# A change to a kernel

A Trainium2 kernel in raw Bass. Each change is traced through the code before it is run; then its result is given, and at the end why.

## The inputs

From the reference program:

~~~python
kernel_name = 'mk_perceiver_d1_seqx_r4_3a2d67'
~~~

The reference program's inputs, by name, type and shape:

~~~text
x: float32 [64, 64, 256]
ctx_1024: float32 [64, 256, 256]
L0_xattn_Wq: float32 [256, 256]
L0_xattn_bq: float32 [256]
L0_xattn_Wk: float32 [256, 256]
L0_xattn_bk: float32 [256]
L0_xattn_Wv: float32 [256, 256]
L0_xattn_bv: float32 [256]
L0_xattn_Wo: float32 [256, 256]
L0_xattn_bo: float32 [256]
L0_attn_w_qkv: float32 [256, 768]
L0_attn_b_qkv: float32 [768]
L0_attn_w_out: float32 [256, 256]
L0_attn_b_out: float32 [256]
L0_ffn_w_gate: float32 [1024, 256]
L0_ffn_w_up: float32 [1024, 256]
L0_ffn_w_down: float32 [256, 1024]
~~~

## The kernel

This version passes the check below. Parts that the changes do not touch are left out, as marked.

~~~python
import concourse.bass as bass
from concourse import mybir
from collections import namedtuple
from contextlib import ExitStack
F32 = mybir.dt.float32
BF16 = mybir.dt.bfloat16
F32R = mybir.dt.float32r
ALU = mybir.AluOpType
ACT = mybir.ActivationFunctionType
AX = mybir.AxisListType
P = 128
L = 64
S = 256
D = 256
H = 16
E = D // H
KT = D // P
# ... lines 18 to 23 left out
def block_kernel(nc, x, ctx_t, wq, bq, wk, bk, wv, bv, wo, bo, w_qkv, b_qk, b_v2, w_out, b_out,
# ... lines 25 to 31 left out
    with ctx:
# ... lines 33 to 36 left out
        psum = ctx.enter_context(nc.psum_tensor("psum", [P, 8, 512], F32))
        bank = [psum[:, i, :] for i in range(8)]
# ... lines 39 to 141 left out
        w3_in = [sem(f"w3_in{i}") for i in range(3)]
        const_set = sem("const_set")
        def on_all(b):
            return b.rearrange("(a n) -> a n", a=1).to_broadcast([P, D])
        k_of = lambda w: w.rearrange("(k p) o -> p k o", p=P)
        SET_Q = [(wq_sb[:], k_of(wq)), (bq_sb[:], bq), (bk_sb[:], bk), (qm_sb[:], q_mask)]
        SET1 = [(bv_sb[:], on_all(bv)), (bo_sb[:], on_all(bo)), (hm_sb[:], h_mask),
                (wo_sb[:], k_of(wo))]
        SET2 = [(wqkv_sb[:], k_of(w_qkv)), (bqk_sb[:], b_qk),
                (bv2_sb[:], on_all(b_v2)), (wout_sb[:], k_of(w_out)),
                (bout_sb[:], on_all(b_out)), (qm4_sb[:], q_mask4),
                (ca_sb[:], causal)]
        SET3 = [(w_raw[0].rearrange("p (k n) -> p k n", k=KT), k_of(w_gate)),
                (w_raw[1].rearrange("p (k n) -> p k n", k=KT), k_of(w_up)),
                (w_raw[2].rearrange("p (k n) -> p k n", k=IT), k_of(w_down))]
        x_in = [sem(f"x_in{j}") for j in range(2)]
        c_in = [sem(f"c_in{s}") for s in range(2)]
        stats = sem("stats")
        rstd_done = sem("rstd_done")
        xn_done = sem("xn_done")
        xb_done = sem("xb_done")
        xt_mm = sem("xt_mm")
        xt_ev = sem("xt_ev")
        x1h_done = sem("x1h_done")
        x1l_done = sem("x1l_done")
        q_mm = sem("q_mm")
        qb_done = sem("qb_done")
        ch_done = sem("ch_done")
        cl_done = sem("cl_done")
        k_mm = sem("k_mm")
        k_ev = sem("k_ev")
        wh_split = sem("wh_split")
        wl_split = sem("wl_split")
        v_mm = sem("v_mm")
        v_ev = sem("v_ev")
        s_mm = sem("s_mm")
        max_done = sem("max_done")
        exp_done = sem("exp_done")
        inv_done = sem("inv_done")
        rm_done = sem("rm_done")
        r_mm = sem("r_mm")
        r_ev = sem("r_ev")
        t_mm = sem("t_mm")
        pt_dve = sem("pt_dve")
        pt_act = sem("pt_act")
        pv_mm = sem("pv_mm")
        op_done = sem("op_done")
        o_ev = sem("o_ev")
        oh2_done = sem("oh2_done")
        ol2_done = sem("ol2_done")
        y_mm = sem("y_mm")
        y_ev = sem("y_ev")
        kp, vp, op, mp = bank[0], bank[1], bank[2], bank[3]
        sp = bank[4:8]
        k_ps = kp.rearrange("p (m s) -> p m s", m=KT)
        v_ps = vp.rearrange("p (m s) -> p m s", m=2)
        o_ps = op[:, 0:KT * P].rearrange("p (m h q) -> p m h q", m=KT, h=2)
        r_ps = op[:, D:2 * D].rearrange("p (k t) -> p k t", k=KT)
        q_ps = mp.rearrange("p (m t) -> p m t", m=KT)
        y_ps = op[:, D:2 * D]
        x_first_ps = op[:, D:2 * D].rearrange("p (k t) -> p k t", k=KT)
        xt_ps = mp[:, 0:D].rearrange("p (k t) -> p k t", k=KT)
        half = lambda hb: slice(64 * hb, 64 * hb + 64)
        rows = lambda g: half(g % 2)
        LN1 = Norm(stats, rstd_done, xn_done)
        def pt_count(t, s, g):
            return (pt_act if g % 2 else pt_dve), t * 4 + s * 2 + g // 2 + 1
        def pe_xt(pe, t, to, n=None):
            pe.wait_ge(xn_done, t + 1)
            if n is not None:
                pe.wait_ge(qb_done, n * 4 + 4)
            for k in range(KT):
                last = nc.tensor.transpose(to[:, k, :], xn[:, k * P:(k + 1) * P], id_sb[:])
            last.then_inc(xt_mm, 1)
        def pe_q(pe, n):
            pe.wait_ge(x1l_done, n * 2 + 2)
            for m in range(KT):
                cols = slice(m * P, (m + 1) * P)
                for i, (w, x) in enumerate(((wqh, x1h), (wqh, x1l), (wql, x1h))):
                    for k in range(KT):
                        last = nc.tensor.matmul(q_ps[:, m, :], w[:, k, cols], x[:, k, :],
                                                start=i + k == 0, stop=i == 2 and k == KT - 1)
            last.then_inc(q_mm, 1)
        def pe_k(pe, t, s):
            b = t * 2 + s
            pe.wait_ge(ch_done, b + 1)
            pe.wait_ge(cl_done, b + 1)
            pe.wait_ge(k_ev, b)
            for m in range(KT):
                cols = slice(m * P, (m + 1) * P)
                for n, (w, c) in enumerate(((wkh, ch), (wkh, cl), (wkl, ch))):
                    for k in range(KT):
                        last = nc.tensor.matmul(k_ps[:, m, :], w[:, k, cols], c[s][:, k, :],
                                                start=n + k == 0, stop=n == 2 and k == KT - 1)
            last.then_inc(k_mm, 1)
        def pe_v(pe, t, s):
            b = t * 2 + s
            pe.wait_ge(ch_done, b + 1)
            pe.wait_ge(cl_done, b + 1)
            pe.wait_ge(v_ev, b)
            for kh in range(2):
                keys = slice(kh * P, (kh + 1) * P)
                for n, (c, w) in enumerate(((ch, wvh), (ch, wvl), (cl, wvh))):
                    for k in range(KT):
                        last = nc.tensor.matmul(v_ps[:, kh, :], c[s][:, k, keys], w[:, k, :],
                                                start=n + k == 0, stop=n == 2 and k == KT - 1)
            last.then_inc(v_mm, 1)
        def pe_scores(pe, t, s, n, j):
            b = t * 2 + s
            pe.wait_ge(k_ev, b + 1)
            for m in range(KT):
                pe.wait_ge(qb_done, n * 4 + 2 * m + 2)
                for c in range(4):
                    if m == 0 and (not isinstance(b, int) or b > 0):
                        moved, count = pt_count(t + s - 1, 1 - s, c)
                        pe.wait_ge(moved, count)
                    rows = slice(32 * c, 32 * c + 32)
                    last = nc.tensor.matmul(sp[c][:, m * S:(m + 1) * S],
                                            qb[m][rows, 2 * j + s, :, :].rearrange("p h q -> p (h q)"),
                                            k_sb[rows, m, :], start=True, stop=True)
                    if m == KT - 1:
                        last.then_inc(s_mm, 1)
# ... lines 264 to 271 stand in the diff
                                                   probs[:, 2 * g + u, kh * P:(kh + 1) * P], id_sb[:])
                last.then_inc(t_mm, 1)
        def pe_r(pe, t, s):
            b = t * 2 + s
            pe.wait_ge(rm_done, b + 1)
            if s == 0 and (not isinstance(t, int) or t > 0):
                pe.wait_ge(y_ev, t)
            for m in range(KT):
                last = nc.tensor.transpose(r_ps[:, m, :], rm[:, m, :], id_sb[:])
            last.then_inc(r_mm, 1)
        def pe_pv(pe, t, s, odd):
            b = t * 2 + s
            if s == 0:
                pe.wait_ge(r_ev, b + 1)
            pe.wait_ge(v_ev, b + 1)
            pe.wait_ge(op_done, b)
            pe.wait_ge(pt_dve, t * 4 + s * 2 + 2)
            pe.wait_ge(pt_act, t * 4 + s * 2 + 2)
            for m in range(KT):
                for kh in range(2):
                    for c in range(4):
                        j = 4 * m + c
                        last = nc.tensor.matmul(op[32 * c:32 * c + 32, m * P:(m + 1) * P],
                                                v_slot(s, odd)[:, kh, 32 * j:32 * j + 32],
                                                probsT[s][:, 2 * c + m, kh, :], start=kh == 0,
                                                stop=kh == 1)
            last.then_inc(pv_mm, 1)
        def pe_out(pe, t):
            pe.wait_ge(o_ev, t * 2 + 2)
            for k in range(KT):
                last = nc.tensor.matmul(y_ps, oT[:, k, :], wo_sb[:, k, :],
                                        start=k == 0, stop=k == KT - 1)
            last.then_inc(y_mm, 1)
        def dve_stats(v, ln, t, src, arrived=None):
            dve_mean(v, ln, t, src, arrived)
            dve_vare(v, ln, t)
        def dve_mean(v, ln, t, src, arrived=None):
            if arrived is not None:
                v.wait_ge(arrived[0], arrived[1])
            v.wait_ge(ln.stats, t * 3)
            v.wait_ge(ln.xn_done, t)
            nc.vector.bn_stats(stat[:], src).then_inc(ln.stats, 1)
            v.drain()
            nc.vector.bn_aggr(mv[:], stat[:]).then_inc(ln.stats, 1)
        def dve_vare(v, ln, t):
            v.wait_ge(ln.stats, t * 3 + 2)
            v.wait_ge(ln.rstd_done, t)
            nc.vector.tensor_scalar(vare[:], mv[:, 1:2], EPS, None, ALU.add).then_inc(ln.stats, 1)
        def dve_xn(v, ln, t, src, free, per_tile=1):
            v.wait_ge(ln.rstd_done, t + 1)
            v.wait_ge(free, t * per_tile)
            nc.vector.tensor_scalar(xn[:], src, mv[:, 0:1], rstd[:, 0:1],
                                    ALU.subtract, ALU.mult).then_inc(ln.xn_done, 1)
        def dve_v(v, t, s, odd):
            v.wait_ge(v_mm, t * 2 + s + 1)
            nc.vector.tensor_tensor(v_slot(s, odd)[:], v_ps, bv_sb[:].unsqueeze(1).to_broadcast([P, 2, D]),
                                    ALU.add).then_inc(v_ev, 1)
        def dve_k(v, t, s):
            v.wait_ge(k_mm, t * 2 + s + 1)
            nc.vector.tensor_tensor(k_sb[:], k_ps, bk_sb[:].unsqueeze(2).to_broadcast([P, KT, S]),
                                    ALU.add).then_inc(k_ev, 1)
        def dve_q(v, n):
            v.wait_ge(q_mm, n + 1)
            v.wait_ge(s_mm, n * 16)
            for m in range(KT):
                for h in range(2):
                    nc.vector.tensor_scalar(
                        qb[m][:, :, h, :], q_ps[:, m, :].rearrange("p (a q) -> p a q", a=4),
                        bq_sb[:, m:m + 1], qm_sb[:, h:h + 1], ALU.add,
                        ALU.mult).then_inc(qb_done, 1)
        def dve_pt(v, t, s, groups):
            b = t * 2 + s
            for g in groups:
                v.wait_ge(t_mm, b * 4 + g + 1)
                nc.vector.tensor_copy(probsT[s][:, 2 * g:2 * g + 2, :, :].rearrange("p a b c -> p (a b c)"),
                                      sp[g]).then_inc(pt_dve, 1)
        def dve_inverse(v, t, s):
            b = t * 2 + s
            v.wait_ge(exp_done, b * 8 + 8)
            v.wait_ge(rm_done, b)
# ... lines 352 to 377 left out
        def act_xt(a, t, n, j, turned):
            a.wait_ge(xt_mm, t + 1)
            a.wait_ge(x1l_done, t)
            nc.scalar.activation(xnT[:], turned, ACT.Copy).then_inc(xt_ev, 1)
            a.wait_ge(q_mm, n)
            nc.scalar.activation(x1h[:, :, j * P:(j + 1) * P], turned, ACT.Copy).then_inc(x1h_done, 1)
        def act_c(a, t, s):
            a.wait_ge(c_in[s], (t + 1) * 16)
            if not isinstance(t, int) or t > 0:
                a.wait_ge(v_mm, t * 2 + s - 1)
                a.wait_ge(k_mm, t * 2 + s - 1)
            nc.scalar.activation(ch[s][:], c_sb[s][:], ACT.Copy).then_inc(ch_done, 1)
# ... lines 390 to 401 left out
        def act_exp(a, t, s, before=None, groups=range(4)):
            b = t * 2 + s
            a.wait_ge(inv_done, b)
            for g in groups:
# ... lines 406 to 408 left out
                for u in range(2):
                    j = 2 * g + u
                    nc.scalar.activation(probs[:, j, :], sp[g][:, u * S:(u + 1) * S], ACT.Exp,
                                         bias=nmax[:, j:j + 1],
                                         accum_out=rsum[:, j:j + 1]).then_inc(exp_done, 1)
# ... lines 414 to 417 left out
        def pool_xl1(p, t, j):
            p.wait_ge(xt_ev, t + 1)
            p.wait_ge(x1h_done, t + 1)
            cols = slice(j * P, (j + 1) * P)
            nc.gpsimd.tensor_tensor(x1l[:, :, cols], xnT[:], x1h[:, :, cols].bitcast(F32),
                                    ALU.subtract).then_inc(x1l_done, 1)
# ... lines 424 to 427 left out
        def pool_c(p, t, s):
            p.wait_ge(ch_done, t * 2 + s + 1)
            nc.gpsimd.tensor_tensor(cl[s][:], c_sb[s][:], ch[s][:].bitcast(F32),
                                    ALU.subtract).then_inc(cl_done, 1)
# ... lines 432 to 629 left out
        both = s_both.rearrange("p (a b) -> p a b", b=L)
# ... lines 631 to 887 left out
                for k in range(KT):
                    last = nc.tensor.matmul(u_ps[n], xqT[:, k, :], wu_b[:, k, n * 512:(n + 1) * 512],
                                            start=k == 0, stop=k == KT - 1)
                last.then_inc(up_mm, 1)
        def pe_gate_up(pe, t):
            for n in range(2):
                pe_gate(pe, t, n)
            pe_up(pe, t)
        def pe_ht(pe, t, par):
            pe.wait_ge(hs_done, t + 1)
            pe.wait_ge(ht_ev, t * 2)
            for n in range(2):
                for c in range(4):
                    f = (4 * n + c) * P
                    last = nc.tensor.transpose(h_ps[n][:, c * P:(c + 1) * P], hq[par][:, f:f + P],
                                               id_sb[:])
                last.then_inc(ht_mm, 1)
        def pe_down(pe, t):
            pe.wait_ge(dn_done, t)
            if isinstance(t, int) and t == 0:
                pe.wait_ge(y2_ev, NT)
                pe.wait_ge(xh_done, NT)
            for k in range(IT):
                if k % 4 == 0:
                    pe.wait_ge(ht_ev, t * 2 + k // 4 + 1)
                last = nc.tensor.matmul(d_ps, hqT[:, k, :], wd_b[:, k, :],
                                        start=k == 0, stop=k == IT - 1)
            last.then_inc(down_mm, 1)
        with nc.Block() as block:
            @block.sync
            def _(sp_):
                sp_.dma_start(x_sb[0][:], x_v[0]).then_inc(x_in[0], 16)
                sp_.dma_start(c_sb[0][:], c_v[0, 0]).then_inc(c_in[0], 16)
                sp_.dma_start(x_sb[1][:], x_v[1]).then_inc(x_in[1], 16)
                sp_.dma_start(wv_sb[:], k_of(wv)).then_inc(wv_in, 16)
                sp_.dma_start(c_sb[1][:], c_v[0, 1]).then_inc(c_in[1], 16)
                for dst, src in SET1:
                    sp_.dma_start(dst, src).then_inc(w1_in, 16)
                def body(t, j, ahead2=True):
                    if ahead2:
                        sp_.wait_ge(xn_done, t + 1)
                        sp_.wait_ge(xb_done, t + 1)
                        sp_.dma_start(x_sb[j][:], x_v[bass.ds(t + 2, 1)].rearrange(
                            "a p d -> (a p) d")).then_inc(x_in[j], 16)
                    for s in range(2):
                        sp_.wait_ge(ch_done, t * 2 + s + 1)
                        sp_.wait_ge(cl_done, t * 2 + s + 1)
                        sp_.dma_start(c_sb[s][:], c_v[bass.ds(t + 1, 1), s].rearrange(
                            "a p k s -> (a p) k s")).then_inc(c_in[s], 16)
                body(0, 0)
                for i, (dst, src) in enumerate(SET3):
                    body(1 + i, (1 + i) % 2)
                    sp_.dma_start(dst, src).then_inc(w3_in[i], 16)
                for dst, src in SET2:
                    sp_.dma_start(dst, src).then_inc(w2_in, 16)
                with sp_.Fori(2, NT // 2 - 1) as n:
                    body(n * 2, 0)
                    body(n * 2 + 1, 1)
                body(NT - 2, 0, ahead2=False)
                with sp_.Fori(0, NT // 2) as n:
                    for par in range(2):
                        sp_.wait_ge(fin_done, n * 2 + par + 1)
                        sp_.dma_start(out_v[bass.ds(n * 2 + par, 1)].rearrange("a p d -> (a p) d"),
                                      y_sb[par][:]).then_inc(out_done[par], 16)
                for par in range(2):
                    sp_.wait_ge(out_done[par], 16 * (NT // 2))
            @block.tensor
            def _(pe):
                pe.wait_ge(const_set, 2)
                for i in range(8):
                    nc.tensor.matmul(sp[0][:, 0:P], ones[:], ones[:], start=True, stop=True)
                pe.wait_ge(id_in, 16)
                pe_xt(pe, 0, x_first_ps)
                for i in range(4):
                    nc.tensor.matmul(sp[0][:, 0:P], ones[:], ones[:], start=True, stop=True)
                pe.wait_ge(wl_split, 1)
                pe_k(pe, 0, 0)
                pe_xt(pe, 1, xt_ps)
                pe.wait_ge(wl_split, 2)
                pe_v(pe, 0, 0)
                pe.wait_ge(wl_split, 3)
                pe_q(pe, 0)
                pe_scores(pe, 0, 0, 0, 0)
# ... lines 971 to 977 stand in the diff
                        pe_out(pe, t - 1)
                    pe_scores(pe, t, 1, n, j)
                    pe_r(pe, t, 0)
                    if j == 1:
                        pe_q(pe, n + 1)
                    pe_k(pe, t + 1, 0)
# ... lines 984 to 989 stand in the diff
                    pe_pv(pe, t, 0, j)
                    pe_scores(pe, t + 1, 0, n + j, 1 - j)
                    pe_pv(pe, t, 1, j)
                    pe_r(pe, t, 1)
                body(0, 0, 0, first=True)
                pe.wait_ge(w1_in, 16 * len(SET1))
                body(1, 0, 1)
                with pe.Fori(1, 4) as n:
                    body(n * 2, n, 0)
                    body(n * 2 + 1, n, 1)
                body(8, 4, 0, wsum=True)
                body(9, 4, 1)
                with pe.Fori(5, NT // 2 - 1) as n:
                    body(n * 2, n, 0)
                    body(n * 2 + 1, n, 1)
                body(NT - 2, NT // 2 - 1, 0, ahead2=False)
                t = NT - 1
                pe_k(pe, t, 1)
                pe_v(pe, t, 1)
                pe_transpose(pe, t, 0)
                pe_out(pe, t - 1)
                pe.wait_ge(k_ev, 2 * NT)
                pe_xt2(pe, 0, x0_ps)
                pe_scores(pe, t, 1, NT // 2 - 1, 1)
                pe_r(pe, t, 0)
                pe_xt2(pe, 1, x0_ps)
                pe_pv(pe, t, 0, 1)
                pe.wait_ge(w2l_split, 4)
                pe.wait_ge(qb_done, 2 * NT)
                pe_k2(pe, 0, 0)
                pe_v2(pe, 0, 0, 0)
                pe_transpose(pe, t, 1)
                pe_q2(pe, 0, 0)
                pe.wait_ge(v2b_done, 1)
                pe_xt2(pe, 2, x0_ps)
                pe_pv(pe, t, 1, 1)
                pe_r(pe, t, 1)
                pe.wait_ge(xh_done, 3)
                pe_v2(pe, 1, 0, 1)
                pe.wait_ge(b_set, 2)
                pe_scores2(pe, 0, 0, 0, 0)
                pe.wait_ge(v2b_done, 2)
                pe_xt2(pe, 3, x0_ps)
                pe_out(pe, t)
                pe_k2(pe, 1, 1)
                pe_xt2(pe, 4, x0_ps)
                pe.wait_ge(xh_done, 5)
                pe.wait_ge(r_ev, 2 * NT)
                pe.wait_ge(y_ev, NT)
                def body2(t, n, i, first=False, ahead5=True, project=True, ahead2=True, ahead1=True):
                    here, there = i // 2, 1 - i // 2
                    if ahead1:
                        if i % 2:
                            pe_scores2(pe, t + 1, n + 1, there, 0)
                        else:
                            pe_scores2(pe, t + 1, n, here, 1)
                    pe_transpose2(pe, t)
                    if ahead5:
                        pe.wait_ge(v2b_done, t + 2)
                        pe_xt2(pe, t + 5, x0_ps)
                    pe_r2(pe, t)
                    if project:
                        if i % 2:
                            pe_k2(pe, n + 2, here)
                        else:
                            pe_q2(pe, n + 1, there)
                    if not first:
                        pe_out2(pe, t - 1)
                    if ahead2:
                        if ahead5:
                            pe.wait_ge(xh_done, t + 6)
                        pe_v2(pe, t + 2, there, i % 2)
                    pe_pv2(pe, t)
                for t in range(4):
                    body2(t, t // 2, t, first=t == 0)
                with pe.Fori(1, NT // 4 - 2) as q:
                    for i in range(4):
                        body2(q * 4 + i, q * 2 + i // 2, i)
                for t in range(NT - 8, NT - 2):
                    body2(t, t // 2, t % 4, ahead5=t + 5 < NT, project=t + 3 < NT,
                          ahead2=t + 2 < NT, ahead1=t + 1 < NT)
                t = NT - 2
                pe_scores2(pe, t + 1, t // 2, 1, 1)
                pe_transpose2(pe, t)
                pe_r2(pe, t)
                pe_out2(pe, t - 1)
                pe.wait_ge(pt2_ev, 2 * NT - 3)
                pe_xq(pe, 0)
                pe_pv2(pe, t)
                pe.wait_ge(wq_step, 36)
                pe.wait_ge(kk_ev, NT)
                pe.wait_ge(qq_ev, NT)
                pe_gate(pe, 0, 0)
                pe.wait_ge(v2b_done, NT)
                pe.wait_ge(xh_done, NT)
                pe_gate(pe, 0, 1)
                pe.wait_ge(sub_done, NT)
                pe_up(pe, 0)
                t = NT - 1
                pe_transpose2(pe, t)
                pe_out2(pe, t - 1)
# ... lines 1091 to 1096 left out
                def body(t, par, ahead2=True):
                    if ahead2:
                        pe_xq(pe, t + 2)
                    pe_ht(pe, t, par)
                    if ahead2:
                        pe_gate_up(pe, t + 2)
                    pe_down(pe, t)
# ... lines 1104 to 1108 left out
                body(NT - 2, 0, ahead2=False)
                body(NT - 1, 1, ahead2=False)
            @block.vector
            def _(v):
# ... lines 1113 to 1134 left out
                def body(t, n, j, first=False, scale=False, ahead2=True, ahead3=True):
                    if first:
                        dve_stats(v, LN1, t + 2, x_sb[j][:], (x_in[j], (n + 2) * 16))
                    if ahead2:
                        dve_xn(v, LN1, t + 2, x_sb[j][:], xt_mm)
                    dve_k(v, t, 1)
                    if not first:
                        dve_o(v, t - 1, 1)
                    dve_inverse(v, t, 0)
                    dve_pt(v, t, 0, (0, 2))
                    if not first:
                        dve_y(v, t - 1)
                    dve_v(v, t, 1, j)
                    dve_max(v, t, 1)
                    if j == 1:
                        dve_q(v, n + 1)
                    dve_k(v, t + 1, 0)
                    dve_v(v, t + 1, 0, 1 - j)
                    if scale:
                        dve_wscale(v)
                    dve_pt(v, t, 1, (0, 2))
                    dve_inverse(v, t, 1)
                    if ahead3 and j == 0:
                        dve_stats(v, LN1, t + 3, x_sb[1 - j][:], (x_in[1 - j], (n + 2 + j) * 16))
                    dve_o_prod(v, t, 0)
                    if ahead3 and j == 1:
                        dve_stats(v, LN1, t + 3, x_sb[1 - j][:], (x_in[1 - j], (n + 2 + j) * 16))
                    dve_max(v, t + 1, 0)
                    dve_o_sum(v, t, 0)
                body(0, 0, 0, first=True)
# ... lines 1165 to 1175 left out
                body(NT - 2, NT // 2 - 1, 0, ahead2=False, ahead3=False)
# ... lines 1177 to 1197 left out
                                        ALU.add).then_inc(b_set, 1)
                nc.vector.tensor_copy(ca_b[:], ca_sb[:].unsqueeze(1).to_broadcast([P, 8, L]))\
                  .then_inc(b_set, 1)
                dve_v2(v, 0, 0)
                dve_stats(v, LN2, 3, at(3))
                dve_inverse(v, t, 1)
                dve_pt(v, t, 1, (0, 2))
                dve_xn(v, LN2, 3, at(3), xt2_mm)
                dve_o(v, t, 1)
                dve_v2(v, 1, 1)
                dve_stats(v, LN2, 4, at(4))
                dve_max2(v, 0)
                v.wait_ge(wq_step, 36)
                dve_sub2(v, 0)
                dve_xn(v, LN2, 4, at(4), xt2_mm)
                dve_y(v, t)
                dve_stats(v, LN2, 5, at(5))
                dve_sum2(v, 0)
                dve_xn(v, LN2, 5, at(5), xt2_mm)
                def body2(t):
                    if t > 0:
                        dve_o2(v, t - 1)
                    if t + 1 < NT:
                        dve_max2(v, t + 1)
                        dve_sub2(v, t + 1)
                    if t + 6 < NT:
                        dve_stats(v, LN2, t + 6, at(t + 6))
                    if t > 0:
                        dve_y2(v, t - 1)
                    if t == NT - 6:
                        dve_mean(v, LN3, 0, at(0))
                    if t == NT - 5:
                        v.wait_ge(xt2_mm, NT)
                    if t in (NT - 5, NT - 3):
                        dve_xn(v, LN3, (t - NT + 5) // 2, at((t - NT + 5) // 2), xs_done)
                        dve_absmax_x(v, (t - NT + 5) // 2)
                    if t in (NT - 4, NT - 2):
                        dve_scale_x(v, (t - NT + 4) // 2)
                        dve_mean(v, LN3, (t - NT + 6) // 2, at((t - NT + 6) // 2))
                    if t + 1 < NT:
                        dve_sum2(v, t + 1)
                    if t + 6 < NT:
                        dve_xn(v, LN2, t + 6, at(t + 6), xt2_mm)
                    if t + 2 < NT:
                        dve_v2(v, t + 2, t % 2)
                for t in range(NT):
                    body2(t)
                dve_hid(v, 0, 0)
                def body(t, par):
                    if t == 1:
                        dve_y2(v, NT - 1)
                    dve_hmax(v, t, par)
                    dve_unit_h(v, t)
                    dve_scale_h(v, t)
                    if t + 2 < NT:
                        dve_absmax_x(v, t + 2)
                        dve_scale_x(v, t + 2)
                    if t + 3 < NT:
                        dve_mean(v, LN3, t + 3, at(t + 3))
                    if t == 0:
                        dve_o2(v, NT - 1)
                    if t + 1 < NT:
                        dve_hid(v, t + 1, 1 - par)
                for t in range(NT):
                    body(t, t % 2)
            @block.scalar
            def _(a):
                a.dma_start(id_sb[:], ident).then_inc(id_in, 16)
                a.dma_start(wk_sb[:], k_of(wk)).then_inc(wk_in, 16)
                for dst, src in SET_Q:
                    a.dma_start(dst, src).then_inc(wq_in, 16)
                act_c(a, 0, 0)
                a.wait_ge(wk_in, 16)
                nc.scalar.activation(wkh[:], wk_sb[:], ACT.Copy).then_inc(wh_split, 1)
                act_xt(a, 0, 0, 0, x_first_ps)
                a.wait_ge(wv_in, 16)
                nc.scalar.activation(wvh[:], wv_sb[:], ACT.Copy).then_inc(wh_split, 1)
                a.wait_ge(wq_in, 16 * len(SET_Q))
                nc.scalar.activation(wqh[:], wq_sb[:], ACT.Copy).then_inc(wh_split, 1)
                act_xt(a, 1, 0, 1, xt_ps)
# ... lines 1278 to 1284 stand in the diff
                    if pieces:
                        act_wabs(a, pieces[0])
                    if w2 is not None:
                        act_w2h(a, w2)
                    act_r(a, t, 0)
                    act_exp(a, t, 1)
                    act_pt(a, t, 1)
                    if first:
# ... lines 1293 to 1298 stand in the diff
                body(0, 0, 0, first=True)
                body(1, 0, 1)
                for i in range(6):
                    body(2 + i, 1 + i // 2, i % 2, (2 * i, 2 * i + 1))
                with a.Fori(4, 11) as n:
                    body(n * 2, n, 0)
                    body(n * 2 + 1, n, 1)
                for i in range(4):
                    body(22 + i, 11 + i // 2, i % 2, w2=i)
                with a.Fori(13, NT // 2 - 1) as n:
                    body(n * 2, n, 0)
                    body(n * 2 + 1, n, 1)
                body(NT - 2, NT // 2 - 1, 0, ahead2=False)
                t = NT - 1
                act_pt(a, t, 0)
                a.wait_ge(x1l_done, NT)
                a.wait_ge(v_mm, 2 * NT - 1)
                act_xt2(a, 0, 0, 0, x0_ps)
                act_r(a, t, 0)
                act_exp(a, t, 1, None, (0, 1))
                act_xt2(a, 1, 0, 1, x0_ps)
                act_exp(a, t, 1, None, (2, 3))
                a.wait_ge(cl_done, 2 * NT)
                act_k2(a, 0, 0)
                act_pt(a, t, 1)
                act_q2(a, 0, 0)
                a.wait_ge(k_mm, 2 * NT)
                a.wait_ge(v_mm, 2 * NT)
                act_xt2(a, 2, 1, 0, x0_ps)
                act_r(a, t, 1)
                act_xt2(a, 3, 1, 1, x0_ps)
                act_k2(a, 1, 1)
                act_exp2(a, 0)
                act_xt2(a, 4, 0, 0, x0_ps)
                a.wait_ge(const_set, 3)
                a.wait_ge(op_done, 2 * NT)
                def body2(t):
                    act_v2(a, t, t % 2)
                    if 0 < t < NT - 1:
                        act_oh2(a, t - 1)
                    act_pt2(a, t)
                    if t + 5 < NT:
                        act_xt2(a, t + 5, (t + 5) // 2 % 2, (t + 5) % 2, x0_ps)
                    act_r2(a, t)
                    if t == NT - 2:
                        act_xqt(a, 0)
                    if t + 1 < NT:
                        act_exp2(a, t + 1)
                    if t + 3 < NT:
                        n = (t + 3) // 2
                        if t % 2:
                            act_k2(a, n, n % 2)
                        else:
                            act_q2(a, n, n % 2)
                for t in range(NT - 3):
                    body2(t)
                act_scale_x(a, 0)
                body2(NT - 3)
                body2(NT - 2)
                act_scale_x(a, 1)
                act_silu(a, 0, 0)
                act_pt2(a, NT - 1)
                act_xqt(a, 1)
                act_v2(a, NT - 1, 1)
                act_r2(a, NT - 1)
                def body(t, par):
                    if 0 < t < NT - 1:
                        act_xqt(a, t + 1)
                    if t > 0:
                        act_ht(a, t - 1)
                    if t + 2 < NT:
                        act_xn3(a, t + 2)
                    if t + 1 < NT:
                        act_silu(a, t + 1, 1 - par)
                    if t + 2 < NT:
                        act_scale_x(a, t + 2)
                    if t > 0:
                        act_down(a, t - 1, 1 - par)
                for t in range(NT):
                    body(t, t % 2)
                act_ht(a, NT - 1)
                act_down(a, NT - 1, 1)
            @block.gpsimd
            def _(p):
                p.wait_ge(const_set, 1)
                pool_rstd(p, LN1, 0)
                pool_c(p, 0, 0)
                pool_rstd(p, LN1, 1)
                pool_xl1(p, 0, 0)
                pool_xl1(p, 1, 1)
                pool_c(p, 0, 1)
                p.wait_ge(w1_in, 16 * len(SET1))
                for j in range(2):
                    pool_xb(p, j, 0, j)
                def body(t, n, j, w2=None, piece=None, first=False, ahead2=True):
                    if ahead2:
                        pool_rstd(p, LN1, t + 2)
                    if not first:
# ... lines 1397 to 1403 stand in the diff
                        pool_wround(p, piece)
                        pool_wclip(p, piece)
# ... lines 1406 to 1411 stand in the diff
                        pool_w2l(p, w2)
                body(0, 0, 0, first=True)
                body(1, 0, 1)
                with p.Fori(1, 4) as n:
                    body(n * 2, n, 0)
                    body(n * 2 + 1, n, 1)
                body(8, 4, 0)
                for i in range(12):
                    body(9 + i, (9 + i) // 2, (9 + i) % 2, piece=i)
                body(21, 10, 1)
                body(22, 11, 0)
                for i in range(4):
                    body(23 + i, (23 + i) // 2, (23 + i) % 2, i)
                body(27, 13, 1)
                with p.Fori(14, NT // 2 - 1) as n:
                    body(n * 2, n, 0)
                    body(n * 2 + 1, n, 1)
                body(NT - 2, NT // 2 - 1, 0, ahead2=False)
                t = NT - 1
                pool_rstd(p, LN2, 0)
                pool_rm(p, t, 0)
                pool_rstd(p, LN2, 1)
                pool_xl(p, 0, 0, 0)
                pool_rstd(p, LN2, 2)
                pool_xl(p, 1, 0, 1)
                p.wait_ge(wq_step, 36)
                pool_kbd4(p, 0, 0, 0, 0)
                pool_rstd(p, LN2, 3)
                pool_rm(p, t, 1)
                pool_kbd4(p, 1, 0, 0, 1)
                pool_xl(p, 2, 1, 0)
                pool_rstd(p, LN2, 4)
                pool_xl(p, 3, 1, 1)
                for i in range(4):
                    pool_xb2(p, i)
                pool_rstd(p, LN2, 5)
                pool_xb2(p, 4)
                pool_xl(p, 4, 0, 0)
                pool_xb2(p, 5)
                p.wait_ge(r_mm, 2 * NT)
                def body2(t):
                    pool_rm2(p, t)
                    if 0 < t < NT - 1:
                        pool_ol2(p, t - 1)
                    if t + 2 < NT:
                        n = (t + 2) // 2
                        pool_kbd4(p, t + 2, n, n % 2, t % 2)
                    if t == NT - 5:
                        pool_rstd3(p, 0)
                    if t + 6 < NT:
                        pool_rstd(p, LN2, t + 6)
                    if t + 5 < NT:
                        pool_xl(p, t + 5, (t + 5) // 2 % 2, (t + 5) % 2)
                    if t + 6 < NT:
                        pool_xb2(p, t + 6)
                for t in range(NT - 3):
                    body2(t)
                pool_fgu(p, 0, 0)
                pool_rstd3(p, 1)
                body2(NT - 3)
                body2(NT - 2)
                pool_fgu(p, 1, 1)
                body2(NT - 1)
                pool_shift3(p, 2)
                def body(t, par):
                    pool_fd_h(p, t, par)
                    if t + 2 < NT:
                        pool_fgu(p, t + 2, par)
                    if t + 3 < NT:
                        pool_shift3(p, t + 3)
                    if t > 0:
                        pool_fin(p, t - 1, 1 - par)
                for t in range(NT):
                    body(t, t % 2)
                pool_fin(p, NT - 1, 1)
_NAMES = ["x", "ctx_t", "wq", "bq", "wk", "bk", "wv", "bv", "wo", "bo", "w_qkv", "b_qk", "b_v2", "w_out",
          "b_out", "w_gate", "w_up", "w_down", "ident", "q_mask", "q_mask4", "h_mask", "causal"]
def kernel(**inputs):
    import numpy as np
    import concourse.bacc as bacc
# ... lines 1492 to 1519 left out
~~~

## The check

Each version is built for the chip and then run in the instruction-level simulator with its race detector on. The run must end, and the outputs must be finite and agree with the reference within bounds. A version can fail by a data race, a semaphore race, a deadlock, NaN or inf, wrong values, a read of memory that it has not written, or a refusal by the build. The simulator fills memory that was never written with NaN and refuses most reads of bytes that still belong to an earlier tile.

## Change 1, to the kernel above

~~~diff
--- before.py
+++ after.py
@@ -264,8 +264,8 @@
         def pe_transpose(pe, t, s, groups=range(4)):
             b = t * 2 + s
             for g in groups:
-                pe.wait_ge(exp_done, b * 8 + 2 * g + 2)
                 for u in range(2):
+                    pe.wait_ge(exp_done, b * 8 + 2 * g + u + 1)
                     for kh in range(2):
                         c = (2 * u + kh) * P
                         last = nc.tensor.transpose(sp[g][:, c:c + P],
@@ -971,7 +971,7 @@
                 def body(t, n, j, first=False, wsum=False, ahead2=True):
                     pe_k(pe, t, 1)
                     pe_v(pe, t, 1)
-                    if ahead2:
+                    if ahead2 and j == 1:
                         pe_xt(pe, t + 2, xt_ps, n)
                     pe_transpose(pe, t, 0)
                     if not first:
@@ -984,6 +984,8 @@
                     pe_v(pe, t + 1, 0)
                     if wsum:
                         pe_wsum(pe, t)
+                    if ahead2 and j == 0:
+                        pe_xt(pe, t + 2, xt_ps, n)
                     pe_transpose(pe, t, 1)
                     if wsum:
                         pe.wait_ge(wscale, 1)
@@ -1278,7 +1280,7 @@
                 act_c(a, 0, 1)
                 act_exp(a, 0, 0)
                 def body(t, n, j, pieces=None, w2=None, first=False, ahead2=True):
-                    if ahead2:
+                    if ahead2 and j == 1:
                         act_xt(a, t + 2, n + 1, j, xt_ps)
                     act_pt(a, t, 0)
                     act_c(a, t + 1, 0 if first else 1)
@@ -1293,6 +1295,8 @@
                         act_c(a, t + 1, 1)
                     if ahead2:
                         act_c(a, t + 2, 0)
+                    if ahead2 and j == 0:
+                        act_xt(a, t + 2, n + 1, j, xt_ps)
                     if pieces:
                         act_wabs(a, pieces[1])
                     act_exp(a, t + 1, 0, (t, 1))
@@ -1397,7 +1401,8 @@
                         pool_c(p, t + 1, 0)
                     pool_rm(p, t, 0)
                     if ahead2:
-                        pool_xl1(p, t + 2, j)
+                        if j == 1:
+                            pool_xl1(p, t + 2, j)
                         pool_xb(p, t + 2, n + 1, j)
                     pool_c(p, t + 1, 0 if first else 1)
                     if piece is not None:
@@ -1406,6 +1411,8 @@
                     pool_rm(p, t, 1)
                     if first:
                         pool_c(p, t + 1, 1)
+                    if ahead2 and j == 0:
+                        pool_xl1(p, t + 2, j)
                     if piece is not None:
                         pool_wcast(p, piece)
                     if w2 is not None:
~~~

### Trace

1. The diff, hunk by hunk.
 - `pe_transpose`: the wait `exp_done >= b*8+2g+2`, once per group, becomes `b*8+2g+u+1`, once per head `u`. It touches `probs` and `sp[g]`, which are banks 4 to 7.
 - PE `body`: `pe_xt(t+2)` stays early only for `j == 1`. It writes `xt_ps`, which is `mp` columns 0:256 in bank 3, and increments `xt_mm`.
 - PE `body`: for `j == 0`, `pe_xt(t+2)` goes after `pe_v(t+1, 0)` and `pe_wsum`, before `pe_transpose(t, 1)`.
 - ACT `body`: `act_xt(t+2)` stays early only for `j == 1`.
 - ACT `body`: for `j == 0`, `act_xt` goes after `act_c(t+2, 0)`. It touches `xnT`, `x1h`, `xt_ev`, `x1h_done`.
 - Pool `body`: `pool_xl1` stays early only for `j == 1`.
 - Pool `body`: for `j == 0`, `pool_xl1` goes after `pool_rm(t, 1)`. It touches `x1l`, `x1l_done`.

2. Counting in `pe_transpose`. `act_exp` issues, for each g and u, one activation into `probs[:, 2g+u, :]` with `.then_inc(exp_done, 1)`, so a pair (t, s) makes 8 increments.
 For b=0, g=0: u=0 waits for 1, which head 0 meets; u=1 waits for 2. For b=0, g=3: the waits are 7 and 8. For b=9, g=1: the waits are 75 and 76, which are heads 2 and 3 of that block.
 All increments come from ACT in order, so each count names one producer. Does `transpose(..., probs[:, 2*g + u, ...])` read a head not yet written? No: the threshold is exactly that head's exponential. The `probs` read is covered.

3. The destination of those transposes. The output is `sp[g][:, c:c + P]` with `c = (2 * u + kh) * P`. For u=0 that is columns 0:128 and 128:256; for u=1 it is 256:384 and 384:512.
 The exponential of head u reads `sp[g][:, u * S:(u + 1) * S]` with S=256: columns 0:256 for u=0 and 256:512 for u=1.
 Are the bytes disjoint between the u=0 transposes and the u=1 exponential? Yes: the transposes overwrite only scores that head 0's exponential has consumed. There is no overlap in bytes.

4. The bank, however, is shared. `sp = bank[4:8]`, and `bank[i]` is `psum[:, i, :]` with 512 fp32 values, a whole 2 KiB bank. Both accesses use all 128 partitions, so all four quadrants.
 The Trainium skill's PSUM page says two different engines on one bank × quadrant at the same time raise `PSUM_COLLISION`, disjoint columns included, and that PSUM must be guarded by bank and not by address.
 What orders PE's u=0 write against ACT's u=1 read? Take t=0, s=0, g=0.
 - ACT finishes the exponential of head 0 and `exp_done` becomes 1. The next printed instruction in the inner `u` loop is the exponential of head 1, reading bank 4 columns 256:512, with no wait between.
 - PE, at `wait_ge(exp_done, 1)`, passes and transposes head 0 into bank 4 columns 0:256.
 - PE's next wait, for 2, comes only after both u=0 transposes have been issued.
 
 ACT never waits for `t_mm` between the two heads, and `t_mm` is incremented only by the group's last transpose. Nothing places the u=0 transposes after the u=1 read, or the read before them.

5. Could another wait close that pair on some schedule? The lines 406-408 of `act_exp` are left out, but they stand before the `u` loop; they hold ACT back before head 0 and cannot separate head 1 from PE.
 On the PE side, before `pe_transpose(t, 0)` stand `pe_k`, `pe_v` and `pe_out(t-1)`. Their waits concern `ch_done`, `cl_done`, `k_ev`, `v_ev`, `o_ev`, none of them the current `exp_done` pair.
 If PE is late, the read may already have ended by chance, but no semaphore says so. The old wait `b*8+2g+2` required both exponentials of the bank before any transpose; that was the ordering, and the diff removed it.
 The same holds for every g, both s, and every trip before t=NT-1. The skill adds that a colliding read mostly returns wrong data, so this is a conflict between PE and ACT and not only a formality.

6. The `xt_ps` move: is `act_xt(t+2)` for j=0 finished before PE overwrites bank 3? The next write is `pe_xt(t+3)` in the j=1 body, which waits `xn_done >= t+4`.
 `dve_xn(t+3)` needs `rstd_done >= t+4`, fed by `pool_rstd(p, LN1, t+3)` at the top of Pool's next body. That is behind this body's `pool_xl1(t+2)`, whose waits are `xt_ev >= t+3` and `x1h_done >= t+3`. Those two are the increments of both reads in `act_xt`.
 For t=2 the chain is `xt_ev` 5, then `rstd_done` 6, `xn_done` 6, `pe_xt(5)`. It closes on `p.wait_ge(x1h_done, t + 1)`, provided `rstd_done` comes from Pool (the body of `pool_rstd` is left out).
 From j=1 back to j=0, `pe_q(n+1)` waits `x1l_done >= 2n+4`, which is all four tiles of the two pairs, and `pe_xt` then waits `qb_done >= 4n+8`. Bank 3 is handed over.

7. Does the move deadlock? For t=0: PE reaches `pe_xt(2)` after `pe_v(1, 0)`; it needs `xn_done` 3, which DVE makes at the top of body 0 from `rstd_done` 3 and `xt_mm` 2.
 ACT's `act_pt(0, 1)` needs `pe_transpose(0, 1)`, which follows `pe_xt(2)` on PE; `pe_xt` waits on nothing that ACT makes later. `act_c(2, 0)` needs `v_mm` 3 and `k_mm` 3, both earlier on PE. `act_xt(2)` then finds `xt_mm` 3, `x1l_done` 2 and `q_mm` 1.
 Pool's `pool_xl1(2)` follows `pool_rm(0, 1)`, and `pe_r(0, 1)` needs only the latter. For t=1 (j=1), `act_xt(3)` wants `x1l_done` 3, made at the end of Pool's body 0. No cycle appears in the printed lines.

8. `xnT`, `x1h` and `x1l` reuse: `act_xt` still waits `x1l_done >= t` and `q_mm >= n`, and `pool_xl1` still follows `x1h_done`. These are unchanged and sufficient.
 In body 8, `pe_wsum` now immediately precedes `pe_xt(10)`. Its bank is in left-out lines, so whether it meets bank 3 stays undecided.

9. Weighing. Operands are unchanged in kind, so a refusal is unlikely, and no bytes go unwritten. The fault is in step 4: the u=0 transposes write a bank that ACT may still be reading for u=1, with no ordering. It is met first at block 0, group 0, long before any output comparison. The forecast is a data race, in its PSUM bank form. The doubt left is whether the race detector counts whole banks rather than bytes.

Verdict before the run: it fails with a data race (chance of passing: 10 in 100).

### Result

The version failed with a data race.

~~~text
PsumBankConflict: PSUM bank conflict (core 0): PE WRITE(psum) and the earlier Activation READ(psum) both use PSUM bank 4, partitions 0-31, and nothing orders them: the earlier instruction is Activation instruction #17 and engine PE is only synchronized with Activation instructions through #16.
Prior Instruction I-7098 : ACT Activation out=[dt.float32@probs_set+256:[[2048, 128], [1, 256]], dt.float32@rsum_set+1:[[8, 128], [1, 1]]] in=[dt.float32@psum_set+2304:[[4096, 128], [1, 256]], dt.float32@nmax_set+1:[[8, 128], [1, 1]], 1, 0] func=ActivationFunctionType.Exp  update:S[exp_done]++1
Current Instruction I-319 :  PE Matmult wait:S[exp_done]>=1 out=[dt.float32@psum_set+2048:[[4096, 128], [1, 128]]] in=[dt.float32@id_sb_set:[[128, 128], [1, 128]], dt.float32@probs_set:[[2048, 128], [1, 128]]] start_tensor_calc=True stop_tensor_calc=True is_transpose=True tile_size=(128, 128) tile_position=(0, 0) 
~~~

## Trying a fix

Step 4 of the trace found this fault. PE's transpose waits only for `exp_done` >= 1 and writes bank 4, while Activation instruction #17, head 1's exponential, still reads that bank; PE is synchronized through #16. The group wait for both heads must return before the `u` loop.

~~~diff
--- before.py
+++ after.py
@@ -265,6 +265,6 @@
             b = t * 2 + s
             for g in groups:
+                pe.wait_ge(exp_done, b * 8 + 2 * g + 2)
                 for u in range(2):
-                    pe.wait_ge(exp_done, b * 8 + 2 * g + u + 1)
                     for kh in range(2):
                         c = (2 * u + kh) * P
~~~

With `exp_done` >= b*8+2g+2 ahead of both heads, every transpose of a group follows both exponentials that read its bank, as in the passing kernel. The move of `pe_xt`, `act_xt` and `pool_xl1` for `j == 0` stays. Its risk is a second fault that the early stop hid: bank 3 between `act_xt` and the next `pe_xt` rests on the unprinted body of `pool_rstd`, and `xnT` or `xb` reuse may have leaned on the old order. Chance of passing: 66 in 100.

The patched version passed the check.

The run confirms that the group wait removes the conflict and that the version as a whole passes; it was not run on a chip. The patch cures the fault. It takes back the `pe_transpose` hunk and gives up the overlap of one head's transposes with the next head's exponential in one bank. The moved `pe_xt`, `act_xt` and `pool_xl1` stay and passed together; no run tested any of them alone.

## Why change 1 failed

The deciding rule is on the PSUM page of the Trainium skill: two engines must be ordered by bank × quadrant, not by address. Before the change, `pe.wait_ge(exp_done, b * 8 + 2 * g + 2)` stood for the last read of the bank, so both exponentials were complete before any transpose into it.

A chip would be harmed if the two accesses overlap, which the adjacent issue on ACT makes likely (not run).

The trace in hindsight. The forecast was right, and step 4 decided it.

Step 5 is false where "before `pe_transpose(t, 0)` stand `pe_k`, `pe_v` and `pe_out(t-1)`": `pe_out` follows that transpose, and for j=1 `pe_xt` precedes it. The conclusion is unaffected.

Step 9's doubt is settled: the checker compares bank and partitions, not bytes. Steps 6 and 8 rested in part on the unprinted `pool_rstd` and `pe_wsum`. The patched version keeps the moved calls and passes, so the check found neither a race nor a deadlock in them, as steps 6 and 7 expected.

To carry over. When a wait on several reads of one PSUM bank is split into finer waits, check that another engine's access cannot enter that bank in the same 32-partition quadrant while a remaining read there is pending. Disjoint columns do not separate the two.
